# A change to a kernel

A Trainium2 kernel in raw Bass. Each change is traced through the code before it is run; then its result is given, and at the end why.

## The inputs

From the reference program:

~~~python
kernel_name = 'mk_adaln_d1_jaxref_r4_5d569c'
~~~

The reference program's inputs, by name, type and shape:

~~~text
L0_attn_x: float32 [4, 2048, 256]
L0_attn_head_dim_mask: int32 [128]
L0_attn_w_q: float32 [256, 128]
L0_attn_w_k: float32 [256, 128]
L0_attn_w_v: float32 [256, 128]
L0_attn_w_o: float32 [128, 256]
L0_ffn_shared_gate: float32 [512, 256]
L0_ffn_shared_up: float32 [512, 256]
L0_ffn_shared_down: float32 [256, 512]
L0_ffn_gate_w: float32 [8, 256, 512]
L0_ffn_up_w: float32 [8, 256, 512]
L0_ffn_down_w: float32 [8, 512, 256]
L0_ffn_router_w: float32 [8, 256]
L0_ffn_routing_bias: float32 [8]
L0_c: float32 [4, 256]
L0_wmod: float32 [256, 1536]
~~~

## The kernel

This version passes the check below. Parts that the changes do not touch are left out, as marked.

~~~python
from contextlib import ExitStack
from itertools import chain
import numpy as np
import concourse.bass as bass
from concourse import mybir
F32 = mybir.dt.float32
F32R = mybir.dt.float32r
BF16 = mybir.dt.bfloat16
I32 = mybir.dt.int32
U32 = mybir.dt.uint32
ALU = mybir.AluOpType
ACT = mybir.ActivationFunctionType
AX_X = mybir.AxisListType.X
P = 128
# ... lines 15 to 17 left out
def product(pe, out, l_hi, l_lo, r_hi, r_lo, first=True, last=True):
# ... lines 19 to 21 left out
def hold(eng, d, semaphore, value):
    eng.wait_ge(semaphore, value)
    eng.sem_inc(d.passed, 1)
def attention_phase(nc, d, x, cT_in, wmod, wqkv, wo, mask, router_w, router_bias):
    NB, S, H = x.shape
    D = P
    HC = H // P
    NT = S // P
    GQ = 256
    NG = S // GQ
    ALL = NB * NG
    SCALE = float(D) ** -0.5
    PAIR = 1024
    HALF = NT // 2
    RING = 3 * HALF
    QS = NG + 1
    with ExitStack() as ctx:
        sb = lambda n, s, t: ctx.enter_context(nc.sbuf_tensor(n, s, t))
        sem = lambda n: ctx.enter_context(nc.semaphore(n))
# ... lines 41 to 43 left out
        y_bank = ctx.enter_context(nc.psum_tensor("y_bank", [P, 512], F32))
        rows, ident = d.mod_rows, d.ident
        W = d.piece
        region = lambda n, s, t, o: nc.alloc_sbuf_tensor_at(n, s, t, offset=o)
        at = lambda k: d.z_at + 4 * S * k
# ... lines 49 to 52 left out
        at = lambda k: d.w_shared_at + 4 * k
# ... lines 54 to 66 left out
        piece_raw = sb("piece_raw", [P, W], F32)
# ... lines 68 to 70 left out
        assert nc.sbuf_base >= d.h0_at + 4 * (d.steps // len(d.groups) + 3) * d.row
        wo_hi = sb("wo_hi", [P, 2, H], F32R)
        assert nc.sbuf_base >= d.h0_at + 8 * (d.steps // len(d.groups)) * d.row
        XR = sb("XR", [P, 3, 2, H], F32)
# ... lines 75 to 81 left out
        wmod_rows = region("wmod_rows", [P, 2, HC, 512], F32, d.z_at + 4 * S * 5)
        wmod_sb = flat[:, 0:HC * 6 * H].rearrange("p (k n) -> p k n", k=HC)
# ... lines 84 to 89 stand in the diff
        negmax = sb("negmax", [P, 2], F32)
        esum = sb("esum", [P, 2, 2, 2], F32)
        den = sb("den", [P, 2, 2], F32)
        rden = sb("rden", [P, 2, 2], F32)
        pT_hi = sb("pT_hi", [P, RING, GQ], F32R)
        pT_lo = sb("pT_lo", [P, RING, GQ], F32R)
        early_hi = pT_hi[:, 0:NT, :].rearrange("p (m c) q -> p m c q", c=HC)
        early_lo = pT_lo[:, 0:NT, :].rearrange("p (m c) q -> p m c q", c=HC)
        assert nc.sbuf_base <= d.xT_at
        qT_hi = sb("qT_hi", [P, QS, GQ], F32R)
# ... lines 100 to 105 stand in the diff
        x_in = [sem(f"x_in{i}") for i in range(3)]
        xr_in = [sem(f"xr_in{i}") for i in range(3)]
# ... lines 108 to 121 left out
        y_mm, x1_done = sem("y_mm"), sem("x1_done")
# ... lines 123 to 152 left out
        def store(sp, G):
# ... lines 154 to 156 left out
            if G + 3 < ALL:
                sp.wait_ge(d.stats1_done, 2 * G + 2)
# ... lines 159 to 164 left out
        def _(sp):
# ... lines 166 to 169 left out
                sp.dma_start(XS[:, m % 3], x_v[m // NG, :, t:t + 2, :]).then_inc(x_in[m % 3], 16)
            def load_piece(i):
# ... lines 172 to 179 stand in the diff
            chunk(0)
            chunk(1)
# ... lines 182 to 186 left out
            sp.dma_start(d.mod_d.rearrange("o (b k n) -> (o b) k n", b=NB, k=2), row_buf).then_inc(rows_moved, 16)
            sp.wait_ge(rows_moved, 16)
            sp.dma_start(rows[:, :, :],
                         d.mod_d.rearrange("o (b n) -> o b n", b=NB)[:, :, 0:3 * H].to_broadcast([P, NB, 3 * H])
# ... lines 191 to 197 left out
            for G in range(ALL):
# ... lines 199 to 212 left out
                if G == NG * (NB - 1) + 5:
# ... lines 214 to 216 left out
                    sp.dma_start(d.w_shared[:].bitcast(F32), d.w_parts[0].rearrange("p a n -> p (a n)")
                                 ).then_inc(d.shared_ready, 16)
# ... lines 219 to 222 left out
        def _(pool):
            d.set_constants(pool)
            def reciprocal_deviation(m):
                pool.wait_ge(stats_done, 4 * m + 4)
                pool.tensor_scalar(veps[:, m % 3, :], mv[:, m % 3, :, 1], EPS, None, ALU.add).then_inc(rstd_done, 1)
# ... lines 228 to 230 left out
            def normalise(m):
                pool.wait_ge(rstd_done, 2 * m + 2)
                for t in range(2):
                    pool.tensor_scalar(XS[:, m % 3, t, :], XS[:, m % 3, t, :], mv[:, m % 3, t, 0:1],
                                       rstd[:, m % 3, t:t + 1], ALU.subtract, ALU.mult).then_inc(xhat_done, 1)
# ... lines 236 to 240 left out
            def bounded(gate, n):
                pool.tensor_scalar(sign[:], gate, 0.0, 2.0, ALU.is_ge, ALU.mult).then_inc(row_fix, 1)
# ... lines 243 to 245 left out
                pool.tensor_tensor(gate, gate, sign[:], ALU.mult).then_inc(row_fix, 1)
                pool.wait_ge(row_fix, n + 3)
                pool.tensor_scalar(gate, gate, FLOOR, None, ALU.max).then_inc(row_fix, 1)
                pool.wait_ge(row_fix, n + 4)
                pool.tensor_tensor(gate, gate, sign[:], ALU.mult).then_inc(row_fix, 1)
                pool.wait_ge(row_fix, n + 5)
            def output_weights(b):
                if b >= 2:
                    pool.wait_ge(y_mm, NG * (b - 1))
                pool.tensor_tensor(wo_gated[:], wo_masked[:], rows[:, b, 0:H], ALU.mult).then_inc(wo_split, 1)
# ... lines 256 to 269 left out
            pool.tensor_scalar(row_buf[:, 1, 0:H], row_buf[:, 1, 0:H], 1.0, None, ALU.add).then_inc(row_fix, 1)
            reciprocal_deviation(NG + 2)
            normalise(NG + 2)
            rows_low(NG + 1)
            pool.wait_ge(rows_moved, 32)
# ... lines 275 to 283 stand in the diff
                if m > NG + 1:
                    rows_low(m)
# ... lines 286 to 418 left out
        def _(pe):
# ... lines 420 to 535 left out
            def project(G):
# ... lines 537 to 546 left out
                mm.then_inc(y_mm, 1)
# ... lines 548 to 589 left out
        def _(dve):
# ... lines 591 to 597 left out
            def normalise(m):
                dve.wait_ge(rstd_done, 2 * m + 2)
                for t in range(2):
                    dve.tensor_scalar(XS[:, m % 3, t, :], XS[:, m % 3, t, :], mv[:, m % 3, t, 0:1],
                                      rstd[:, m % 3, t:t + 1], ALU.subtract, ALU.mult).then_inc(xhat_done, 1)
# ... lines 603 to 611 left out
            def values_queries_low(m):
# ... lines 613 to 617 left out
                dve.scalar_tensor_tensor(out=lo, in0=vq_home(m)[:, GQ:2 * GQ], scalar=SCALE, in1=hi.bitcast(F32),
                                         op0=ALU.mult, op1=ALU.subtract).then_inc(vq_lo_done, 1)
            def queries_low(m):
                dve.wait_ge(vq_hi_done, 2 * m + 1)
                hi, lo = q_of(m)
                dve.scalar_tensor_tensor(out=lo, in0=vq_home(m)[:, GQ:2 * GQ], scalar=SCALE, in1=hi.bitcast(F32),
                                         op0=ALU.mult, op1=ALU.subtract).then_inc(vq_lo_done, 1)
# ... lines 625 to 631 left out
            dve.tensor_scalar(ce[:], ce[:], 1.0, None, ALU.add).then_inc(silu_c, 1)
# ... lines 633 to 635 left out
            dve.tensor_tensor(cT[:], cT[:], ce[:], ALU.mult).then_inc(silu_c, 1)
# ... lines 637 to 641 left out
            dve.tensor_scalar(mod_cols[:, 1], cols[:, 1], 1.0, None, ALU.add).then_inc(mod_fix, 1)
# ... lines 643 to 653 left out
            dve.tensor_scalar(wo_masked[:], wo_raw, mask_f[:], None, ALU.mult).then_inc(w_split, 1)
# ... lines 655 to 681 left out
            def denominators(G):
                dve.wait_ge(exp_done, 4 * G + 4)
                dve.tensor_reduce(den[:, G % 2, :], esum[:, G % 2, :, :], AX_X, ALU.add).then_inc(den_done, 1)
# ... lines 685 to 689 left out
            def residual(G):
                dve.wait_ge(y_mm, G + 1)
                dve.wait_ge(den_done, 2 * G + 2)
                dve.wait_ge(xr_in[G % 3], 16 * (G // 3 + 1))
                for c in range(2):
                    tile = XR[:, G % 3, c, :]
                    dve.scalar_tensor_tensor(out=tile, in0=y_bank[:, H * c:H * c + H],
                                             scalar=rden[:, G % 2, c:c + 1], in1=tile,
                                             op0=ALU.mult, op1=ALU.add).then_inc(x1_done, 1)
            def residual_statistics(G):
                for c in range(2):
                    dve.wait_ge(x1_done, 2 * G + c + 1)
                    dve.bn_stats(d.stats1[:, 2 * G + c, :], XR[:, G % 3, c, :]).then_inc(d.stats1_done, 1)
# ... lines 703 to 706 left out
            for G in range(ALL):
# ... lines 708 to 717 left out
                for b in range(NB - 1):
                    if G == NG * (b + 1) + 2:
                        dve.wait_ge(d.stats1_done, 2 * NG * (b + 1))
# ... lines 721 to 767 left out
def gated_blocks(ctx, nc, d, tag, count, H, I):
    HC, IC = H // P, I // P
    HALF_IC = IC // 2
    f = Namespace()
    sb = lambda n, s, t: ctx.enter_context(nc.sbuf_tensor(f"{tag}_{n}", s, t))
    sem = lambda n: ctx.enter_context(nc.semaphore(f"{tag}_{n}"))
    f.bank = [ctx.enter_context(nc.psum_tensor(f"{tag}_bank{i}", [P, 512], F32)) for i in range(8)]
    g_bank, u_bank, a_bank, x_bank = f.bank[0:4]
    f.y_bank = f.bank[4:6]
# ... lines 777 to 785 left out
    f.gate_mm, f.up_mm, f.silu_done, f.prod_done = sem("gate_mm"), sem("up_mm"), sem("silu_done"), sem("prod_done")
    f.aT_mm, f.aT_hi_done, f.aT_lo_done = sem("aT_mm"), sem("aT_hi_done"), sem("aT_lo_done")
    f.y_mm, f.y_out = sem("y_mm"), sem("y_out")
    of_two = x_bank[:, 0:2 * HC * P].rearrange("p (c t n) -> p c t n", c=HC, t=2)
# ... lines 790 to 795 left out
    def up_home(k):
        return (u_bank, a_bank)[k % 2]
    def pe_turn_rows(pe, m, columns, rows, ready, value, free=None, taken=0):
        pe.wait_ge(ready, value)
# ... lines 800 to 806 left out
    def pe_turn_two(pe, m, rows, ready, value):
        pe.wait_ge(ready, value)
# ... lines 809 to 814 left out
    def pe_pair_gate_up(pe, m, k, weights, up_free, value, beside=iter(())):
# ... lines 816 to 819 left out
        for out, hi, lo, done in ((g_bank, *weights[0], f.gate_mm), (up_home(k), *weights[1], f.up_mm)):
            if done is f.up_mm and inside(value - 1, count):
                pe.wait_ge(up_free, value)
# ... lines 823 to 835 left out
    def pe_pair_down(pe, t, homes, weights, parts=(0, 1)):
        hi, lo = weights[2]
        for half in parts:
            a_hi, a_lo = aT_home(homes[half])
            for i in range(HALF_IC):
                c = HALF_IC * half + i
                o = 2 * P * i + P * t
                mm = product(pe, f.y_bank[t][:, 0:H], a_hi[:, o:o + P], a_lo[:, o:o + P],
                             hi(c), lo(c), c == 0, c == IC - 1)
        if parts[-1] == 1:
            mm.then_inc(f.y_mm, 1)
    def act_both_high(act, m, k):
        both_high(act, d, x_bank, m, k)
    def act_two_high(act, m, slot):
        act.wait_ge(f.xT_mm, m + 2)
        act.activation(two_rows(xT_hi, slot), of_two, ACT.Copy).then_inc(f.xT_hi_done, 2)
    def act_pair_products_high(act, m, at):
        act.wait_ge(f.prod_done, m + 1)
        act.activation(aT_home(at)[0], prod[:], ACT.Copy).then_inc(f.aT_hi_done, 1)
# ... lines 855 to 867 left out
    def dve_products(dve, m, up):
        dve.wait_ge(f.silu_done, m + 1)
        dve.wait_ge(f.up_mm, m + 1)
        if inside(m - 1, count):
            dve.wait_ge(f.aT_lo_done, m)
        dve.tensor_tensor(prod[:], silu_g[:], up[:, 0:I], ALU.mult).then_inc(f.prod_done, 1)
    f.pair_rows, f.up_home = pair_rows, up_home
    f.pe_turn_rows, f.pe_turn_two = pe_turn_rows, pe_turn_two
    f.pe_pair_gate_up, f.pe_pair_down = pe_pair_gate_up, pe_pair_down
    f.act_both_high, f.act_two_high, f.act_silu = act_both_high, act_two_high, act_silu
    f.act_pair_products_high = act_pair_products_high
    f.dve_both_low, f.dve_two_low, f.dve_products = dve_both_low, dve_two_low, dve_products
# ... lines 880 to 884 left out
    H = d.row - 4
    b = m // d.TB
    return d.mod_rows[:, b:b + d.NB // 2 + 1:d.NB // 2, k * H:k * H + H]
def both_rows(t, k):
    first = k // 2 % 2
    return t[:, first:3:2 - first, :, k % 2, :]
def normalise_rows(act, d, m):
    for part in range(2):
        n = m + d.steps * part
        act.activation(rows_at(d, m)[:, part, :], d.Z[:, d.home(n), :], ACT.Identity, scale=d.rstd[:, n:n + 1],
                       bias=d.offset[:, n:n + 1]).then_inc(d.norm_done, 1)
def scale_rows(dve, d, m):
    dve.wait_ge(d.norm_done, 2 * m + 2)
    dve.tensor_tensor(rows_at(d, m), rows_at(d, m), both_halves(d, m, 2), ALU.mult).then_inc(d.scaled_done, 1)
def shift_rows(dve, d, m):
    dve.wait_ge(d.scaled_done, m + 1)
    dve.tensor_tensor(rows_at(d, m), rows_at(d, m), both_halves(d, m, 1), ALU.add).then_inc(d.rows_ready, 1)
def turn_rows_of(pe, d, bank, m):
    HC = (d.row - 4) // P
# ... lines 904 to 916 left out
def join_statistics(dve, d, b):
# ... lines 918 to 922 left out
    dve.tensor_tensor(both, mean(0), mean(1), ALU.add).then_inc(d.moments, 1)
    dve.tensor_tensor(squares, second(0), second(1), ALU.add).then_inc(d.moments, 1)
    dve.wait_ge(d.moments, 5 * b + 3)
    dve.scalar_tensor_tensor(out=gap, in0=gap, scalar=(d.row - 4) / 4.0, in1=gap,
                             op0=ALU.mult, op1=ALU.mult).then_inc(d.moments, 1)
    dve.wait_ge(d.moments, 5 * b + 4)
    dve.tensor_tensor(squares, squares, gap, ALU.add).then_inc(d.moments, 1)
# ... lines 930 to 936 left out
def offsets(dve, d, first, last):
    tb = slice(d.TB * first, d.TB * last + d.TB)
    dve.wait_ge(d.rstd_done, 2 * last + 2)
    dve.scalar_tensor_tensor(out=d.offset[:, tb], in0=d.mean_sum[:, tb], scalar=-0.5, in1=d.rstd[:, tb],
                             op0=ALU.mult, op1=ALU.mult).then_inc(d.offset_done, 1)
# ... lines 942 to 945 left out
def columns_of(parts, lo_at, o, n):
    return lambda c: parts[:, o + n * c:o + n * c + n], lambda c: parts[:, lo_at + o + n * c:lo_at + o + n * c + n]
def ffn_phase(nc, d, out):
    E, I, W, ROW = d.E, d.I, d.piece, d.row
    H = ROW - 4
    HC, IC = H // P, I // P
    NB, NT, TB = d.NB, d.NT, d.TB
    T = P * NT
    STEPS = d.steps
    ALL = STEPS + d.extra
    B = d.blocks
    NP = d.pairs
    L0 = ALL + 2 * NP
    LATE = NT - ALL
    GROUPS = len(d.groups)
    GS = STEPS // GROUPS
    RING = d.ring
# ... lines 963 to 984 stand in the diff
    with ExitStack() as ctx:
        sb = lambda n, s, t: ctx.enter_context(nc.sbuf_tensor(n, s, t))
        sem = lambda n: ctx.enter_context(nc.semaphore(n))
        f = gated_blocks(ctx, nc, d, "f", L0 + LATE, H, I)
# ... lines 989 to 992 left out
        spare = d.spare
        SLOT = 2 * GS * ROW
        in_slot = lambda ap: ap.rearrange("p (s t h) -> p s t h", s=2, t=GS)
# ... lines 996 to 1005 stand in the diff
        late_norm = of_two(more[:, o:o + 2 * H])
        assert o + 2 * H <= SLOT
        h = more[:, SLOT:SLOT + 4 * ROW].rearrange("p (s t h) -> p s t h", s=2, t=2)
        o = SLOT + 4 * ROW
        y, late_vt = (of_two(more[:, o + 2 * H * k:o + 2 * H * k + 2 * H]) for k in range(2))
        assert o + 4 * H <= 2 * SLOT
        rstd, offset = d.rstd, d.offset
# ... lines 1013 to 1016 left out
        slots = d.w_all[:, 0, 0:SLOTS * C * H].bitcast(F32).rearrange("p (r t h) -> p r t h", r=SLOTS, t=C)
        three = lambda n, t=F32: sb(n, [P, GS, 2, E], t)
# ... lines 1019 to 1022 left out
        slot = rest
# ... lines 1024 to 1033 left out
        PLAN_GROUP = GROUPS - 4
        behind = h_rows[PLAN_GROUP % RING].rearrange("p s t h -> p (s t h)")[:, 0:B * E].rearrange(
# ... lines 1036 to 1041 left out
        free_i = sb("free_i", [1, E], I32)
        x_loaded, gate_loaded = d.x_loaded, sem("s_gate_loaded")
# ... lines 1044 to 1050 stand in the diff
        sent = [sem(f"sent{i}") for i in range(RING)]
        free_known, padded, plan = sem("free_known"), sem("padded"), sem("plan")
# ... lines 1053 to 1055 left out
        y_in = [sem(f"y_in{i}") for i in range(SLOTS)]
        y_sum = [sem(f"y_sum{i}") for i in range(SLOTS)]
        gated_done, out_done, stored = sem("gated"), sem("out_done"), sem("stored")
# ... lines 1059 to 1061 left out
        ROUTE = SCORED + 6
        PLAN = 20 + E - 1
# ... lines 1064 to 1069 stand in the diff
        def at(j):
            return slice(j, j + 1) if isinstance(j, int) else ds(j, 1)
# ... lines 1072 to 1079 left out
        def experts(eng, j):
            at_pack = at(j // 2 if isinstance(j, int) else half(j, 0))
# ... lines 1082 to 1090 left out
        def home(m):
            return m % 3 if m < ALL else (0, 3, 1, 2)[(m - ALL) % 4]
        def step_of(s):
            return STEPS + s if s < d.extra else L0 + s - d.extra
        def single_norm(s):
            return early_norm[:, s % 2, :] if s < d.extra else late_norm[:, s % 2, :]
        def single_vt(s):
            return early_vt[:, s % 2, :] if s < d.extra else late_vt[:, s % 2, :]
        def shared_count(m):
# ... lines 1100 to 1105 stand in the diff
                         .to_broadcast([P, NB, H])).then_inc(gate_loaded, 16)
            for j in range(2):
                for k in range(HC):
                    src = d.mod_d.rearrange("o (b j c p) -> p (o j) c b", b=NB, j=4, c=HC)[:, j + 1, k, :]
                    sp.dma_start(d.mod_cols[:, j, k, :], src, allow_slow_non_contiguous=True).then_inc(gate_loaded, 16)
            for semaphore, value in d.x1_stored:
                sp.wait_ge(semaphore, value)
# ... lines 1113 to 1116 left out
            sp.dma_start(d.x_rows[d.spare_row:d.spare_row + 2 * P * E, :].rearrange("(e p) h -> p e h", p=P),
                         d.pad[:].unsqueeze(1).to_broadcast([P, 2 * E, ROW])).then_inc(padded, 16)
# ... lines 1119 to 1128 stand in the diff
                sp.dma_start(d.x_rows[ds(row, 2 * P), :].rearrange("(e p) h -> p e h", p=P),
                             d.pad[:].unsqueeze(1).to_broadcast([P, 2, ROW])).then_inc(padded, 16)
            for b in range(NB):
                sp.wait_ge(x_loaded[b], 16)
# ... lines 1133 to 1140 stand in the diff
                    end = sp.value_load(d.ends_i[0:1, e - 2:e - 1], min_val=0, max_val=2 * NP)
                    hold(sp, d, f.y_mm, end + ALL)
                for k in range(PIECES):
# ... lines 1144 to 1168 stand in the diff
        def _(pool):
            d.set_tables(pool)
            deviations(pool, d, NB - 1)
            for g, (first, size) in enumerate(d.groups):
                pool.wait_ge(rows_ready, first + size)
                pool.wait_ge(placed, 2 * g + 2)
                for i in range(size):
                    for part in range(2):
                        n = STEPS * part + first + i
                        for k in range(2):
                            pool.indirect_dma_start(
                                d.x_rows, bass.IndirectOffsetOnAxis(ap=place_i[:, k, n:n + 1], axis=0),
                                h_rows[g % RING][:, part, i, :], None).then_inc(sent[g % RING], 16)
            pool.wait_ge(padded, 16 * (E + 1))
            pool.wait_ge(plan, PLAN)
            for i in range(RING):
                pool.wait_ge(sent[i], ONCE * (GROUPS // RING))
# ... lines 1186 to 1203 left out
            load(0, 0)
            load(1, 1)
# ... lines 1206 to 1212 stand in the diff
        @block.scalar
        def _(act):
            def normalise(m):
                if m % TB == 0:
                    act.wait_ge(offset_done, m // TB + 1)
# ... lines 1218 to 1223 stand in the diff
            def normalise_single(s):
                if s >= 2:
                    act.wait_ge(f.xT_mm, step_of(s - 2) + 1)
                n = STEPS + s
                act.activation(single_norm(s), Z[:, d.home(n), :], ACT.Identity, scale=rstd[:, n:n + 1],
                               bias=offset[:, n:n + 1]).then_inc(single_done, 1)
            def single_high(s):
                m = step_of(s)
                b = (STEPS + s) // TB
                act.wait_ge(f.xT_mm, m + 1)
                if s == 0:
                    act.wait_ge(gate_loaded, 80)
# ... lines 1236 to 1242 left out
                act.activation(f.pair_rows(f.xT_hi, m), single_vt(s).rearrange("p (c t) -> p c t", t=P),
                               ACT.Copy).then_inc(f.xT_hi_done, 1)
# ... lines 1245 to 1250 stand in the diff
                    act.wait_ge(d.w_ready, 16 * PIECES * e + 64)
                act.activation(of_half(d.w_cur_hi, n), raw_half(e, n), ACT.Copy).then_inc(w_hi_done, 1)
            for n in range(ALL):
                if n + 3 < STEPS:
                    normalise(n + 3)
                elif n + 3 < ALL:
                    normalise_single(n + 3 - STEPS)
                if n >= 1:
                    f.act_pair_products_high(act, n - 1, home(n - 1))
# ... lines 1260 to 1262 left out
                elif n + 2 < ALL:
# ... lines 1264 to 1277 left out
            def output(j, par, t):
                act.wait_ge(f.y_mm, 2 * j + (ALL + t + 1))
# ... lines 1280 to 1326 left out
        def _(pe):
# ... lines 1328 to 1374 left out
            def down_two(j, par, e):
# ... lines 1376 to 1378 left out
                for t in range(2):
                    if inside(j - 1, NP):
                        pe.wait_ge(y_copied, 2 * j + (t - 1))
                    else:
                        pe.wait_ge(f.y_out, ALL - 1 + t)
                    f.pe_pair_down(pe, t, (home(k), home(k + 1)), (None, None, (columns(2 * W), columns(3 * W))))
            def bank_free(m):
                if m >= L0 and m - 2 < L0:
# ... lines 1387 to 1397 stand in the diff
                if 0 < n < ALL - 2:
                    turn(n + 2)
                elif n + 1 == ALL:
# ... lines 1401 to 1403 left out
                if n % GS == 1 and 1 <= n // GS <= GROUPS:
                    ranks(n // GS - 1)
# ... lines 1406 to 1408 left out
                f.pe_pair_gate_up(pe, n, n, shared_weights, f.prod_done, n - 1,
                                  chain(router(n), [lambda: turn(2)] if n == 0 else []) if routed else iter(()))
# ... lines 1411 to 1416 left out
            def step(j, par):
                if par == 0:
                    who[:] = experts(pe, j)
                last = isinstance(j, int) and j == NP - 1
# ... lines 1421 to 1434 left out
            for i in range(LATE):
                m = L0 + i
                if i + 2 < LATE:
# ... lines 1438 to 1440 left out
                elif i % 2:
                    down_pair(m - 3)
                f.pe_pair_gate_up(pe, m, m, shared_weights, f.prod_done, m - 1)
            last = L0 + LATE - 2
            for k in range(2):
                pe.wait_ge(f.aT_lo_done, last + k + 1)
# ... lines 1447 to 1453 stand in the diff
                scale_rows(dve, d, m)
# ... lines 1455 to 1461 left out
            def add_logits(n):
                dve.wait_ge(logit_turned, n // 2 + 1)
# ... lines 1464 to 1479 stand in the diff
                return h_rows[g % RING][:, :, :, H + j].rearrange("p s t -> p t s")
            three_d = lambda v: v[:, :, :, :].rearrange("p t s e -> p (t s) e")
            two_d = lambda v: v[:, :, :].rearrange("p t s -> p (t s)")
            wide = lambda v: two_d(v).unsqueeze(2).to_broadcast([P, 2 * GS, E])
            codes = d.codes[:].unsqueeze(1).to_broadcast([P, 2 * GS, E])
# ... lines 1485 to 1508 left out
            def scores(g):
                first, size = d.groups[g]
# ... lines 1511 to 1517 left out
            def place(g):
                first, size = d.groups[g]
# ... lines 1520 to 1524 left out
                for k, (pick, to) in enumerate(((pick1, riding(g, 1)), (pick2, place2[:]))):
                    routed(dve.tensor_tensor(three_d(coded), three_d(slot), three_d(pick), ALU.mult))
                    routed(dve.tensor_reduce(to, coded[:], AX_X, ALU.add))
                    dve.tensor_copy(in_group(place_i[:, k, :], first, size), to).then_inc(placed, 1)
# ... lines 1529 to 1541 left out
            def plan_counts():
                dve.wait_ge(sent[PLAN_GROUP % RING], ONCE * (PLAN_GROUP // RING + 1))
# ... lines 1544 to 1586 left out
            def tell(j, par):
# ... lines 1588 to 1590 left out
                rows_of = d.block_rows[:, at(j), :].rearrange("p o t -> p (o t)")
                dve.tensor_tensor(is_first[:, par, :], ride[:, par, :, 1], rows_of, ALU.is_equal).then_inc(told, 1)
                dve.wait_ge(told, 4 * j + 1)
                dve.scalar_tensor_tensor(out=goes_to[:, par, :], in0=is_first[:, par, :], scalar=-float(T),
                                         in1=ride[:, par, :, 0], op0=ALU.mult, op1=ALU.add).then_inc(told, 1)
                dve.tensor_tensor(score[:, par, :], is_first[:, par, :], ride[:, par, :, 3], ALU.mult).then_inc(told, 1)
                dve.wait_ge(told, 4 * j + 3)
                dve.tensor_tensor(score[:, par, :], score[:, par, :], ride[:, par, :, 2], ALU.add).then_inc(told, 1)
            def split_low(j, n, e):
                dve.wait_ge(w_hi_done, 2 * j + n + 1)
# ... lines 1601 to 1625 stand in the diff
            d.last_statistics()
            dve.wait_ge(d.stats1_done, NT)
            join_statistics(dve, d, NB - 1)
            for n in range(ALL):
                if n == 2:
# ... lines 1631 to 1638 stand in the diff
                    shared_out(n - 3)
                if n >= 1:
                    f.dve_pair_products_low(dve, n - 1, home(n - 1))
                if n + 2 < STEPS:
                    f.dve_both_low(dve, n + 2, n + 2)
                elif n + 2 < ALL:
                    single_low(n + 2 - STEPS)
                elif n + 1 == ALL:
# ... lines 1647 to 1649 left out
                if n == STEPS + 1:
                    dve.tensor_copy(free_i[:], base[0:1, GROUPS, :]).then_inc(free_known, 1)
                f.dve_products(dve, n, f.up_home(n))
# ... lines 1653 to 1669 left out
            def step(j, par):
                if par == 0:
                    who[:] = experts(dve, j)
                first = isinstance(j, int) and j == 0
# ... lines 1674 to 1680 stand in the diff
                    split_low(j, 1, who[1 + par])
                if inside(j + 1, NP):
# ... lines 1683 to 1685 left out
                f.dve_pair_products_low(dve, m, home(k))
# ... lines 1687 to 1690 left out
                tell(j, par)
                if inside(j + 1, NP):
# ... lines 1693 to 1726 stand in the diff
    d.minus_half = sb("minus_half", [P, 16], F32)
    d.before = sb("before", [P, P], BF16)
# ... lines 1729 to 1753 left out
        H = d.row - 4
# ... lines 1755 to 1768 left out
def layer(nc, x, mask, cT_in, wmod, wqkv, wo, shared_gate, shared_up, shared_down, router_w, router_bias,
          gate_w, up_w, down_w, out):
    d = Namespace()
    NB, S, H = x.shape
    E = router_w.shape[2]
    T = NB * S
    TOP = 2
    d.NB, d.NT, d.E = NB, T // P, E
# ... lines 1777 to 1782 left out
    I = shared_gate.shape[2]
    d.piece = H * I // P
    d.row = H + 4
    d.TB = S // P
# ... lines 1787 to 1791 left out
    d.groups = [(n, chunk) for n in range(0, d.steps, chunk)]
    d.x1 = nc.dram_tensor("x1", (T, H), F32, kind="Internal").ap()
# ... lines 1794 to 1802 stand in the diff
        sb = lambda n, s, t: ctx.enter_context(nc.sbuf_tensor(n, s, t))
        sem = lambda n: ctx.enter_context(nc.semaphore(n))
        d.mod_rows = sb("mod_rows", [P, NB, 3 * H], F32)
        d.stats1 = sb("stats1", [P, T // P, 6], F32)
        d.mean_gap, d.mean_sum, d.squares, d.rstd, d.offset = (
# ... lines 1808 to 1810 left out
        d.stats1_done = sem("stats1_done")
# ... lines 1812 to 1814 left out
        d.shared_ready = sem("shared_ready")
# ... lines 1816 to 1826 left out
        d.w_shared = nc.alloc_sbuf_tensor_at("w_shared", [P, 6 * d.piece], F32R, offset=d.w_shared_at)
        d.first_half = (0, NB // 2)
        batches = [b + NB // 2 * k for b in range(NB // 2) for k in range(2)]
        d.home = lambda n: d.TB * batches.index(n // d.TB) + n % d.TB
# ... lines 1831 to 1836 left out
        d.GS = d.steps // len(d.groups)
        slot = 2 * d.GS * d.row
        d.h0_at = base + 16 * d.piece
        d.xT_at = base + 87040
        h0 = nc.alloc_sbuf_tensor_at("h0_rows", [P, slot], F32, offset=d.h0_at)
        d.h_rows = [h0[:, 0:slot].rearrange("p (s t h) -> p s t h", s=2, t=d.GS)]
        d.xT_hi, d.xT_lo = (nc.alloc_sbuf_tensor_at(n, [P, 3, H // P, 2, P], F32R, offset=d.xT_at + 24 * H * k)
                            for k, n in enumerate(("xT_hi", "xT_lo")))
        d.norm_done, d.scaled_done, d.rows_ready = sem("norm_done"), sem("scaled_done"), sem("rows_ready")
        d.xT_mm, d.xT_hi_done, d.xT_lo_done = sem("xT_mm"), sem("xT_hi_done"), sem("xT_lo_done")
        attention_phase(nc, d, x, cT_in, wmod, wqkv, wo, mask, router_w, router_bias)
        W = d.piece
        sb("w_block", [P, 12 * W], F32)
        at = nc.sbuf_base - 48 * W
        assert at == base
# ... lines 1852 to 1857 stand in the diff
        d.more_at = nc.sbuf_base - 8 * slot
        d.consts.numbers = sb("numbers", [P, d.blocks], F32)
        d.consts.own_rows = sb("own_rows", [P, d.pairs, 2], F32)
        d.tokens = sb("tokens", [P, d.NT], F32)
# ... lines 1862 to 1865 left out
        d.I = I
        ffn_phase(nc, d, out.rearrange("b (p t) h -> b p t h", p=P))
def kernel(**inputs):
# ... lines 1869 to 1872 left out
    H = a["wmod"].shape[0]
    E, _, I = a["ffn_gate_w"].shape
# ... lines 1875 to 1901 left out
~~~

## The check

Each version is built for the chip and then run in the instruction-level simulator with its race detector on. The run must end, and the outputs must be finite and agree with the reference within bounds. A version can fail by a data race, a semaphore race, a deadlock, NaN or inf, wrong values, a read of memory that it has not written, or a refusal by the build. The simulator fills memory that was never written with NaN and refuses most reads of bytes that still belong to an earlier tile. The race detector takes semaphore waits and drains, with what follows from them, as order. Queue order serves between TensorE's matmuls and transposes, except in the row-tile case below; on another engine it does not order a compute instruction's write after an earlier compute instruction's read, whatever the distance. It also counts as data races, when nothing orders them, two engines on one PSUM bank and 32-partition quadrant, reads included; two matmuls from different row tiles of one tiling mode into one bank and quadrant; and two Pool instructions in which different Q7 cores both read or both write the same 16 partitions, the cores being counted from each operand's start partition. A wait on an engine's compute instruction covers its earlier compute instructions. Most reads of SBUF or PSUM bytes last written under another tensor's name are refused, padding included.

## Change 1, to the kernel above

~~~diff
--- before.py
+++ after.py
@@ -84,6 +84,7 @@
         w_raw = flat[:, HC * 6 * H:HC * (6 * H + 3 * D)].rearrange("p (k n) -> p k n", k=HC)
         wo_raw = flat[:, HC * (6 * H + 3 * D):HC * (6 * H + 3 * D) + H]
         row_buf = XR[0:NB, :, :, :].rearrange("p a t h -> p (a t h)")[:, 0:4 * H].rearrange("p (k n) -> p k n", k=2)
+        gate_row = sb("gate_row", [P, H], F32)
         oT_hi = sb("oT_hi", [P, GQ], F32R)
         oT_lo = sb("oT_lo", [P, GQ], F32R)
         bmax = sb("bmax", [P, 2, 3], F32)
@@ -100,6 +101,13 @@
         qT_lo = sb("qT_lo", [P, QS, GQ], F32R)
         assert nc.sbuf_base >= d.xT_at + 48 * H
         PIECES = len(d.matrices)
+        FIRST_GATED = 2
+        def of_gated(i):
+            return FIRST_GATED <= i < FIRST_GATED + NB
+        def loads_up_to(i):
+            return 16 * sum(2 if of_gated(k) else 1 for k in range(i + 1))
+        def splits_up_to(i):
+            return sum(3 if of_gated(k) else 2 for k in range(i + 1))
         piece_in, piece_split, piece_out = sem("piece_in"), sem("piece_split"), sem("piece_out")
         c_loaded, cols_loaded, rows_loaded = sem("c_loaded"), sem("cols_loaded"), sem("rows_loaded")
         w_loaded, wo_loaded = sem("w_loaded"), sem("wo_loaded")
@@ -172,8 +180,11 @@
                 if i:
                     sp.wait_ge(piece_out, 32 * i)
                 sp.dma_start(piece_raw[:], d.matrices[i]).then_inc(piece_in, 16)
+                if of_gated(i):
+                    gate = d.mod_d.rearrange("o (b n) -> o b n", b=NB)[:, i - FIRST_GATED, 3 * H:4 * H]
+                    sp.dma_start(gate_row[:], gate.to_broadcast([P, H])).then_inc(piece_in, 16)
             def store_piece(i):
-                sp.wait_ge(piece_split, 2 * i + 2)
+                sp.wait_ge(piece_split, splits_up_to(i))
                 o = W * (i % 3)
                 for part, src in enumerate((piece_hi[:].bitcast(F32), piece_raw[:])):
                     sp.dma_start(d.w_parts[i // 3, :, part, o:o + W], src).then_inc(piece_out, 16)
@@ -275,9 +286,14 @@
             pool.wait_ge(w_split, 4)
             output_weights(0)
             def split_piece(i):
-                pool.wait_ge(piece_in, 16 * i + 16)
+                pool.wait_ge(piece_in, loads_up_to(i))
+                if of_gated(i):
+                    by_chunk = piece_raw[:].rearrange("p (c h) -> p c h", h=H)
+                    pool.tensor_tensor(by_chunk, by_chunk, gate_row[:].unsqueeze(1).to_broadcast([P, W // H, H]),
+                                       ALU.mult).then_inc(piece_split, 1)
+                    pool.wait_ge(piece_split, splits_up_to(i) - 2)
                 pool.tensor_copy(piece_hi[:], piece_raw[:]).then_inc(piece_split, 1)
-                pool.wait_ge(piece_split, 2 * i + 1)
+                pool.wait_ge(piece_split, splits_up_to(i) - 1)
                 pool.tensor_tensor(piece_raw[:].bitcast(F32R), piece_raw[:], piece_hi[:].bitcast(F32),
                                    ALU.subtract).then_inc(piece_split, 1)
             for m in range(NG + 1, ALL):
@@ -963,22 +979,12 @@
     C = 2
     CHUNKS = NT // C
     SLOTS = 8
-    FIRST = 4
-    chunk_order, chunks_of = [], []
-    resting = iter(range((ALL + FIRST) // C))
+    chunks_of, k = [], 0
     for i in range(LATE):
-        chunks_of.append([])
-        goal = len(chunk_order) + (0 if i < 4 else 1 if i % 2 and i > 9 else 2)
-        if i >= FIRST + 4 and i % 2 == 0:
-            chunks_of[i].append((ALL + i - 4) // C)
-        while len(chunk_order) + len(chunks_of[i]) < goal:
-            chunks_of[i].append(next(resting))
-        first = len(chunk_order)
-        chunk_order += chunks_of[i]
-        chunks_of[i] = list(range(first, len(chunk_order)))
-    assert len(chunk_order) == CHUNKS - 2
-    chunk_order += [CHUNKS - 1, CHUNKS - 2]
-    assert sorted(chunk_order) == list(range(CHUNKS))
+        n = 0 if i < 4 else 1 if i % 2 and 9 < i < LATE - 3 else 2
+        chunks_of.append(range(k, k + n))
+        k += n
+    assert k == CHUNKS
     PIECE = I
     PIECES = 4 * W // PIECE
     Z, rows = d.Z, d.mod_rows
@@ -996,10 +1002,9 @@
         of_two = lambda ap: ap.rearrange("p (a n) -> p a n", a=2)
         more, more_at = d.more, d.more_at
         h_rows = d.h_rows = [d.h_rows[0]] + [in_slot(part[:, o:o + SLOT])
-                                             for part, o in ((spare, 4 * W), (more, 0), (more, SLOT))]
-        early_norm, early_vt, early_gys = (of_two(spare[:, SLOT + 2 * H * k:SLOT + 2 * H * k + 2 * H]) for k in range(3))
-        assert SLOT + 6 * H <= 4 * W
-        gys = [early_gys, of_two(more[:, 0:2 * H])]
+                                             for part, o in ((spare, SLOT + 4 * H), (more, 0), (more, SLOT))]
+        early_norm, early_vt = (of_two(spare[:, SLOT + 2 * H * k:SLOT + 2 * H * k + 2 * H]) for k in range(2))
+        assert 2 * SLOT + 4 * H + 2 * W <= 8 * W
         f.fourth = [nc.alloc_sbuf_tensor_at(n, [P, I], F32R, offset=more_at + 4 * (2 * H + I * k))
                     for k, n in enumerate(("aT_hi3", "aT_lo3"))]
         o = 2 * H + 2 * I
@@ -1044,7 +1049,6 @@
         router_split, offset_done = d.router_split, d.offset_done
         norm_done, scaled_done, rows_ready = d.norm_done, d.scaled_done, d.rows_ready
         single_done, vt_done = sem("single_done"), sem("f_vt_done")
-        gy_done = sem("gy_done")
         logit_mm, logit_copied, logit_turned = sem("logit_mm"), sem("logit_copied"), sem("logit_turned")
         logit_done, prob_done = sem("logit_done"), sem("prob_done")
         route, rank_mm, placed = sem("route"), sem("rank_mm"), sem("placed")
@@ -1064,6 +1068,7 @@
         ONCE = 16 * 2 * 2 * GS
         LOG_E = E.bit_length() - 1
         shared_weights = [columns_of(d.w_shared, 3 * W, W * k, n) for k, n in enumerate((I, I, H))]
+        other_down = columns_of(d.w_down, W, 0, H)
         y_v = d.y_rows[0:2 * T, :].rearrange("(k p t) h -> k p t h", k=2, p=P)
         half = lambda j, par: j // 2 if isinstance(j, int) else (j - par) // 2
         SPLIT_AT = STEPS + 7
@@ -1100,6 +1105,8 @@
             return m + 1 if m < ALL else ALL + m - L0 + 1
         def tile_of(m):
             return m if m < ALL else m - 2 * NP
+        def batch_of(m):
+            return tile_of(m) // TB
         @block.sync
         def _(sp):
             sp.dma_start(rows[:, :, 0:H], d.mod_d.rearrange("o (b n) -> o b n", b=NB)[:, :, 3 * H:4 * H]
@@ -1119,10 +1126,22 @@
             def load_weights(e, k, n):
                 o = n * k
                 part, at_w = (o // W) % 2, o % W
-                src = d.raw[e][part] if o < 2 * W else d.w_parts[(3 + e) // 3, :, part, W * ((3 + e) % 3):W * ((3 + e) % 3) + W]
+                i = d.first_down + e
+                src = d.raw[e][part] if o < 2 * W else d.w_parts[i // 3, :, part, W * (i % 3):W * (i % 3) + W]
                 sp.dma_start(d.w_all[:, e % 2, o:o + n].bitcast(F32), src[:, at_w:at_w + n]).then_inc(d.w_ready, 16)
+            def load_down(b):
+                i = 2 + b
+                if b % 2:
+                    to = d.w_down[:].rearrange("p (a n) -> p a n", a=2)
+                else:
+                    to = d.w_shared[:].rearrange("p (a n) -> p a n", a=2)[:, :, 2 * W:3 * W]
+                sp.dma_start(to.bitcast(F32), d.w_parts[i // 3, :, :, W * (i % 3):W * (i % 3) + W]
+                             ).then_inc(d.shared_ready, 16)
             for k in range(4):
                 load_weights(0, k, W)
+            load_down(1)
+            sp.wait_ge(f.y_mm, TB)
+            load_down(2)
             sp.wait_ge(free_known, 1)
             for e in range(E):
                 row = sp.value_load(free_i[0:1, e:e + 1], min_val=0, max_val=d.all_rows - 2 * P)
@@ -1133,8 +1152,9 @@
             sp.wait_ge(gate_loaded, 80)
             sp.wait_ge(plan, PLAN)
             sp.wait_ge(f.xT_mm, ALL)
-            sp.wait_ge(gy_done, ALL)
-            sp.wait_ge(sent[0], ONCE * (GROUPS // RING))
+            sp.wait_ge(f.y_out, ALL)
+            for i in range(2):
+                sp.wait_ge(sent[i], ONCE * (GROUPS // RING))
             sp.wait_ge(d.w_ready, 64)
             for e in range(1, E):
                 if e >= 2:
@@ -1144,25 +1164,27 @@
                     load_weights(e, k, PIECE)
                     sp.wait_ge(d.w_ready, 16 * (PIECES * (e - 1) + k + 1) + 64)
             def load(k):
-                n = C * chunk_order[k]
+                n = C * k
                 sp.dma_start(slots[:, k % SLOTS], y_v[0, :, n:n + C, :]).then_inc(y_in[k % SLOTS], 16)
+            sp.wait_ge(f.up_mm, L0)
+            load_down(3)
             sp.wait_ge(f.y_mm, L0)
             for t in range(2):
                 sp.wait_ge(y_sent[t], 16 * NP)
             for k in range(SLOTS):
                 load(k)
-            for k in range(CHUNKS):
-                if k == CHUNKS - 2:
-                    continue
+            for k in range(CHUNKS - 1):
+                n = C * k
                 sp.wait_ge(out_done, k + 1)
-                n = C * chunk_order[k]
+                sp.wait_ge(f.y_out, max(ALL, n + C))
                 sp.dma_start(out[n // TB, :, n % TB:n % TB + C, :], Z[:, d.home(n):d.home(n) + C, :]
                              ).then_inc(stored, 16)
                 if k + SLOTS < CHUNKS:
                     load(k + SLOTS)
-            n = C * chunk_order[CHUNKS - 2]
+            n = C * (CHUNKS - 1)
+            sp.wait_ge(out_done, CHUNKS)
             for t in range(C):
-                sp.wait_ge(gy_done, ALL + FIRST + t + 1)
+                sp.wait_ge(f.y_out, n + t + 1)
                 sp.dma_start(out[n // TB, :, n % TB + t, :], Z[:, d.home(n + t), :]).then_inc(stored, 16)
             sp.wait_ge(stored, 16 * (CHUNKS - 1 + C))
         @block.gpsimd
@@ -1206,7 +1228,7 @@
             pairs(pool, step)
             scatter(NP - 1, (NP - 1) % 2)
             for k in range(CHUNKS):
-                n = C * chunk_order[k]
+                n = C * k
                 pool.wait_ge(y_in[k % SLOTS], 16 * (k // SLOTS + 1))
                 pool.dma_start(slots[:, k % SLOTS], y_v[1, :, n:n + C, :], accum_op=ALU.add
                                ).then_inc(y_sum[k % SLOTS], 16)
@@ -1218,6 +1240,9 @@
                     for k in (m // TB, m // TB + NB // 2):
                         act.wait_ge(x_loaded[k], 16)
                 g = m // GS
+                if m == GS:
+                    for semaphore, value in d.x1_stored:
+                        act.wait_ge(semaphore, value)
                 if m % GS == 0 and g >= RING:
                     act.wait_ge(sent[g % RING], ONCE * (g // RING))
                 normalise_rows(act, d, m)
@@ -1245,6 +1270,7 @@
             def split_high(j, n, e):
                 if isinstance(e, int):
                     act.wait_ge(sent[1], ONCE * (GROUPS // RING))
+                    act.wait_ge(f.y_mm, 2 * TB)
                     act.wait_ge(d.w_ready, 64)
                 else:
                     act.wait_ge(f.up_mm, 2 * j + (ALL + n - 1))
@@ -1387,11 +1413,15 @@
                     pe.wait_ge(y_copied, m - ALL - 1)
                 elif m >= 2:
                     pe.wait_ge(f.y_out, shared_count(m - 2))
+            def shared_of(m):
+                return shared_weights[0:2] + [other_down if batch_of(m) % 2 else shared_weights[2]]
             def down_pair(m):
                 pe.wait_ge(f.aT_lo_done, m + 2)
+                if tile_of(m) % TB == 0:
+                    pe.wait_ge(d.shared_ready, 16 * batch_of(m) + 16)
                 for t in range(2):
                     bank_free(m + t)
-                    f.pe_pair_down(pe, t, (home(m), home(m + 1)), shared_weights)
+                    f.pe_pair_down(pe, t, (home(m), home(m + 1)), shared_of(m))
             pe.wait_ge(router_split, 2)
             pe.wait_ge(d.shared_ready, 16)
             for n in range(ALL):
@@ -1447,7 +1477,7 @@
                 for t in range(2):
                     if k == 0:
                         bank_free(last + t)
-                    f.pe_pair_down(pe, t, (home(last), home(last + 1)), shared_weights, (k,))
+                    f.pe_pair_down(pe, t, (home(last), home(last + 1)), shared_of(last), (k,))
         @block.vector
         def _(dve):
             def scale(m):
@@ -1464,16 +1494,14 @@
                 parts = l_bank[:, 0:8 * E].rearrange("p (q k e) -> p q e k", k=2, e=E)
                 pair = logits[:, n % GS:n % GS + 2, :, :].rearrange("p t s e -> p (t s) e")
                 dve.tensor_reduce(pair, parts, AX_X, ALU.add).then_inc(logit_done, 1)
-            def gated(m):
+            chunks_added = []
+            def shared_out(m):
                 dve.wait_ge(f.y_mm, m + 1)
-                if m == 0:
-                    dve.wait_ge(gate_loaded, 80)
-                dve.tensor_tensor(gys[m >= L0][:, m % 2, :], f.y_bank[m % 2][:, 0:H], rows[:, tile_of(m) // TB, 0:H],
-                                  ALU.mult).then_inc(f.y_out, 1)
-            def shared_out(m):
-                dve.wait_ge(f.y_out, shared_count(m))
+                k = tile_of(m) // C
+                if k in chunks_added:
+                    dve.wait_ge(out_done, k + 1)
                 z = Z[:, d.home(tile_of(m)), :]
-                dve.tensor_tensor(z, gys[m >= L0][:, m % 2, :], z, ALU.add).then_inc(gy_done, 1)
+                dve.tensor_tensor(z, f.y_bank[m % 2][:, 0:H], z, ALU.add).then_inc(f.y_out, 1)
             def in_group(t, first, size):
                 return t.rearrange("p (s t) -> p t s", s=2)[:, first:first + size]
             def riding(g, j):
@@ -1601,25 +1629,18 @@
                 dve.tensor_tensor(of_half(d.w_cur_lo, n), raw_half(e, n), of_half(d.w_cur_hi, n).bitcast(F32),
                                   ALU.subtract).then_inc(w_lo_done, 1)
             def gate_chunk(k):
+                if k == 0:
+                    dve.wait_ge(gate_loaded, 80)
                 dve.wait_ge(y_sum[k % SLOTS], 16 * (k // SLOTS + 1))
-                c = chunk_order[k]
-                if ALL + FIRST <= C * c < NT - C:
-                    dve.wait_ge(f.y_out, shared_count(L0 + C * c + C - 1 - ALL))
-                gate = rows[:, C * c // TB, 0:H].unsqueeze(1).to_broadcast([P, C, H])
+                gate = rows[:, C * k // TB, 0:H].unsqueeze(1).to_broadcast([P, C, H])
                 dve.tensor_tensor(slots[:, k % SLOTS], slots[:, k % SLOTS], gate, ALU.mult).then_inc(gated_done, 1)
-            def output_chunk(k):
-                n = C * chunk_order[k]
+            def output_chunk(k, tiles_added):
+                n = C * k
                 own = Z[:, d.home(n):d.home(n) + C, :]
-                dve.wait_ge(gy_done, min(ALL + FIRST, max(ALL, n + C)))
+                dve.wait_ge(f.y_out, min(tiles_added, n + C))
                 dve.wait_ge(gated_done, k + 1)
                 dve.tensor_tensor(own, own, slots[:, k % SLOTS], ALU.add).then_inc(out_done, 1)
-            def add_late(i):
-                k = chunk_order.index((ALL + i) // C)
-                m = L0 + i
-                dve.wait_ge(f.y_mm, m + 1)
-                dve.wait_ge(y_sum[k % SLOTS], 16 * (k // SLOTS + 1))
-                part = slots[:, k % SLOTS, (ALL + i) % C, :]
-                dve.tensor_tensor(part, f.y_bank[m % 2][:, 0:H], part, ALU.add).then_inc(f.y_out, 1)
+                chunks_added.append(k)
             dve.tensor_copy(base[:, 0, :], d.first_row[:, 0:E]).then_inc(d.base_set, 1)
             scale(2)
             shift(2)
@@ -1631,8 +1652,6 @@
                     offsets(dve, d, NB - 1, NB - 1)
                 if n + 3 < STEPS:
                     scale(n + 3)
-                if n >= 3:
-                    gated(n - 3)
                 if n + 3 < STEPS:
                     shift(n + 3)
                 if n >= 3:
@@ -1674,7 +1693,6 @@
                 (m, k), (m1, k1) = (place_of(j, par, n) for n in range(2))
                 f.dve_pair_products_low(dve, m - 1, home(ALL - 1) if first else home(k + 3))
                 if first:
-                    gated(ALL - 3)
                     shared_out(ALL - 3)
                 f.dve_products(dve, m, f.up_home(k))
                 if inside(j - 1, NP):
@@ -1693,34 +1711,25 @@
                     rides(j + 1, 1 - par)
                 if first:
                     for t in range(2):
-                        gated(ALL - 2 + t)
                         shared_out(ALL - 2 + t)
                 f.dve_products(dve, m1, f.up_home(k1))
             pairs(dve, step)
             for i in range(LATE):
                 m = L0 + i
-                if 3 <= i < 3 + FIRST:
-                    gated(m - 3)
+                if i >= 3:
                     shared_out(m - 3)
-                elif i >= 3:
-                    add_late(i - 3)
                 f.dve_pair_products_low(dve, m - 1, home(m - 1))
                 if i + 2 < LATE:
                     single_low(d.extra + i + 2)
-                f.dve_products(dve, m, f.up_home(m))
+                if i < LATE - 1:
+                    f.dve_products(dve, m, f.up_home(m))
                 for k in chunks_of[i]:
                     gate_chunk(k)
-                    output_chunk(k)
+                    output_chunk(k, ALL + max(0, i - 2))
             last = L0 + LATE - 1
-            gate_chunk(CHUNKS - 2)
-            output_chunk(CHUNKS - 2)
+            f.dve_products(dve, last, f.up_home(last))
             f.dve_pair_products_low(dve, last, home(last))
-            add_late(LATE - 3)
-            gate_chunk(CHUNKS - 1)
-            output_chunk(CHUNKS - 1)
-            for m in (last - 1, last):
-                gated(m)
-                dve.wait_ge(out_done, CHUNKS - 1)
+            for m in range(last - 2, last + 1):
                 shared_out(m)
 def constants(nc, d, sb, sem, E, NBLK):
     d.ident = sb("ident", [P, P], F32)
@@ -1794,9 +1803,10 @@
     d.x_rows = nc.dram_tensor("x_rows", (d.all_rows, d.row), F32, kind="Internal").ap()
     d.mod_d = nc.dram_tensor("mod_d", (1, NB * 4 * H), F32, kind="Internal").ap()
     d.y_rows = nc.dram_tensor("y_rows", (TOP * T + P, H), F32, kind="Internal").ap()
-    d.w_parts = nc.dram_tensor("w_parts", ((E + 5) // 3, P, 2, 3 * d.piece), F32, kind="Internal").ap()
+    d.first_down = 2 + NB
+    d.w_parts = nc.dram_tensor("w_parts", ((d.first_down + E + 2) // 3, P, 2, 3 * d.piece), F32, kind="Internal").ap()
     one_row = lambda a: a.rearrange("p a b -> p (a b)")
-    d.matrices = [one_row(a) for a in (shared_gate, shared_up, shared_down)]
+    d.matrices = [one_row(a) for a in (shared_gate, shared_up) + NB * (shared_down,)]
     d.matrices += [one_row(down_w[e]) for e in range(E)]
     d.raw = [[one_row(a[e]) for a in (gate_w, up_w)] for e in range(E)]
     with ExitStack() as ctx:
@@ -1852,6 +1862,7 @@
         d.w_all = nc.alloc_sbuf_tensor_at("w_all", [P, 2, 4 * W], F32R, offset=at)
         d.w_cur_hi, d.w_cur_lo = (nc.alloc_sbuf_tensor_at(n, [P, 2 * H // P, I], F32R, offset=at + 8 * W * k)
                                   for k, n in ((4, "w_cur_hi"), (5, "w_cur_lo")))
+        d.w_down = nc.alloc_sbuf_tensor_at("w_down", [P, 2 * W], F32R, offset=at + 16 * W + 4 * (2 * slot + 4 * H))
         d.spare = nc.alloc_sbuf_tensor_at("spare_rows", [P, 8 * W], F32, offset=at + 16 * W)
         d.mod_cols = sb("mod_cols1", [P, 2, H // P, NB], F32)
         d.more = sb("more_rows", [P, 2 * slot], F32)
~~~

### Trace

1. The hunks in order.
- Attention buffers: new `gate_row` [P,H] F32; helpers `loads_up_to` and `splits_up_to`.
- SP `load_piece`: a second DMA on `piece_in` for pieces 2 to NB+1. `store_piece` waits on the new split counts.
- Pool `split_piece`: an added in-place multiply on `piece_raw`.
- FFN constants: `chunk_order` is removed and chunks run in order.
- `h_rows[1]` moves to SLOT+4H inside `spare`; `early_gys` and `gys` go; `gy_done` goes.
- `other_down` over `w_down`, and `batch_of`.
- SP: `load_down(1)`, a wait on `f.y_mm`, `load_down(2)`, later `load_down(3)`, all on `d.shared_ready`. Waits become `f.y_out` and `sent[0..1]`.
- Output stores wait on `f.y_out`. Act gains waits at m == GS and in `split_high`.
- PE `down_pair` waits on `shared_ready` per batch and picks weights per batch.
- DVE: `gated` and `add_late` go; `shared_out` adds PSUM straight into Z.
- `layer`: `first_down`, a larger `w_parts`, four shared-down pieces, and `w_down`.

2. Sizes. `y_bank` holds 2H = 512 columns, so H = 256 and row = 260. With I = 512, W = 1024. `o + 2 * H <= SLOT` needs 4H + 2I = 2048, which GS = 4 (SLOT = 2080) meets. Taking S = 2048 gives TB = 16, and NB = 4 gives NT = 64, CHUNKS = 32. The old count (18 trips of 2, minus 6) gives 30 = CHUNKS-2 at LATE = 22. The new one gives 36 minus 4 (i = 11, 13, 15, 17), which is 32. So ALL = 42 and `assert k == CHUNKS` holds.

3. Piece counts. Does the Pool wait match? For i = 0: loads 16, splits 2. For i = 2: loads 16+16+32 = 64, splits 7. The multiply brings `piece_split` to 5, and the wait is 7-2 = 5. The copy brings 6, and the wait is 6. The subtraction brings 7, and `store_piece` waits for 7. For i = 5: loads 160, splits 16. Both DMAs of a piece must land to reach the value, and the next piece is issued only after `piece_out` 32*i. That also keeps `gate_row` from being overwritten while Pool reads it. The operands are all SBUF, legal for Pool. Counts close.

4. The gate row in DRAM. `mod_d` is stored with `rows_moved`, and SP waits for 16. The loop that calls `load_piece(2)` is left out, so its place after that wait cannot be traced. `gate_row` takes 1024 bytes below `assert nc.sbuf_base <= d.xT_at`; the total cannot be formed from the printed lines.

5. The regions in `spare`, in floats: `h_rows[0]` 0..2080, early norm and vt 2080..3104, `h_rows[1]` 3104..5184, `w_down` 5184..7232, under 8192. `w_all[:,1]` is 0..4096, `w_cur_hi` 4096..6144, `w_cur_lo` 6144..8192. Can expert 1's load strike `h_rows[1]`? SP now waits for `sent[0]` and `sent[1]`. Can `split_high(0)` strike `w_down` while batch 1 reads it? Act waits `f.y_mm, 2 * TB` = 32, so tiles 16..31 are finished. `load_down(3)` comes after `f.up_mm, L0`, so the last routed gate/up matmuls have read `w_cur`. These overlaps close, and each reader uses the name its DMA wrote.

6. Output order. At i, `shared_out` has run through tile ALL+i-3, so `tiles_added` = 40+i for i >= 3. At i = 4 chunks 0 and 1 wait for y_out 2 and 4. At i = 21, chunks 30 and 31 wait for min(61, 62) = 61 and min(61, 64) = 61. Tiles 61, 62 and 63 are added after the loop, each behind its `out_done`. SP stores chunks 0 to 30 only after `out_done` reaches k+1 and `f.y_out` reaches max(42, n+2), hence both additions, and chunk 31 tile by tile, at `f.y_out` 63 and 64. Does the ring stall? Chunk 31 needs the store of chunk 23, y_out 48, and DVE has passed 61. No stall.

7. Bank reuse. `bank_free` uses `f.y_out, shared_count(m - 2)`, and `f.y_out` now rises on the instruction that reads the bank and writes Z. It covers the same PSUM read, so the bank is free when PE passes.

8. Now `shared_ready`. The attention phase's DMA gives 16. SP then issues `load_down(1)`, does `sp.wait_ge(f.y_mm, TB)`, and issues `load_down(2)`. Both raise `d.shared_ready` by 16. PE in `down_pair(16)` does `pe.wait_ge(d.shared_ready, 16 * batch_of(m) + 16)`, which is 32, and reads `w_down`, which of these two loads only `load_down(1)` writes. Must `load_down(1)` be complete before `load_down(2)` starts?

9. The test: `f.y_mm >= 16` says tile 15's down product is done. The PE work before it has passed only the waits for 16 on `shared_ready`; the wait for 32 stands after tile 15, at tile 16. So the `y_mm` wait carries no completion of `load_down(1)`. SP itself has no wait for `shared_ready` 32 between the two loads, and the hunk prints those adjacent lines whole. Both DMAs may therefore be in flight when PE waits for 32.

10. The Trainium skill's DMA page says that completion is not FIFO per issuing engine, and that two DMAs in flight sharing one semaphore let a wait pass on the later DMA's increments before the earlier one has landed. Here 16 plus part of the increments of each load can meet 32 with `w_down` unfinished. By contrast, `load_weights` for e >= 1 waits on `d.w_ready` after each piece, and `piece_in` is waited for its full sum.

11. Is the same true of 48 and 64? `load_down(3)` waits for `f.up_mm, L0`. Tile 32's down product already waited for 48, and the routed phase follows it on PE, so by then 1 and 2 are complete. Only the wait for 32 is ambiguous. In simulated time `load_down(1)` would probably land long before tile 16, so the values would come out right; the ambiguity is in the order, independent of schedule.

12. Weighing: counts, regions and chunk order close. Left open are the hidden `load_piece` schedule and the SBUF assert. The finding on every schedule is that PE's wait for `shared_ready` 32 can be met by increments of either `load_down(1)` or `load_down(2)`, which nothing orders. The missing data order on `w_down` follows from the same place, but the semaphore form is expected to be reported first. The forecast is a semaphore race.

Verdict before the run: it fails with a semaphore race (chance of passing: 12 in 100).

### Result

The version failed with a data race.

~~~text
RaceCondition: Single-core race (core 0)
WRITE(spare_rows_9004) without proper synchronization with prior op READ(XR) which is DVE instruction #957, but this WRITE is only synchronized with DVE instructions through #953.
Prior Instruction I-16264 : DVE BNStats wait:S[x1_done]>=64 out=[dt.float32@stats1_set+378:[[384, 128], [1, 6]]] in=[dt.float32@XR_set+768:[[1536, 128], [1, 256]]]  update:S[stats1_done]++1
Current Instruction I-10300 : ACT Activation wait:S[x1_out2]>=160 out=[dt.float32@spare_rows_9004_set+3104:[[8192, 128], [1, 256]]] in=[dt.float32@Z_49_set+1024:[[16384, 128], [1, 256]], dt.float32@offset1_set+4:[[64, 128], [1, 1]], dt.float32@rstd1_set+4:[[64, 128], [1, 1]], 0] func=ActivationFunctionType.Identity  update:S[norm_done]++1
~~~

## Trying a fix

The message: ACT's `normalise_rows` at m = 4 writes `spare_rows` from 3104, the new home of `h_rows[1]`, over `XR`. Its prior is DVE's last `bn_stats` (#957, `x1_done` 64, entry 63), reading `XR` at 768, group 31, c = 1. The shift to `SLOT + 4 * H` sets it off. The waits added at `m == GS` on `d.x1_stored` cover DMAs issued after `x1_done`; `residual_statistics` reads beside them, so they do not cover #957. ACT needs `d.stats1_done` at NT = 64, waited at that same place, before the slot's first write. Steps 8 to 10 hold too: `load_down(2)` needs a wait for 32 before it. Before `load_down(1)` the patch adds an SP wait for 16 in the same way, which keeps its increments behind the 16 that PE's first wait counts.

~~~diff
--- before.py
+++ after.py
@@ -1140,5 +1140,7 @@
             for k in range(4):
                 load_weights(0, k, W)
+            sp.wait_ge(d.shared_ready, 16)
             load_down(1)
+            sp.wait_ge(d.shared_ready, 32)
             sp.wait_ge(f.y_mm, TB)
             load_down(2)
@@ -1244,4 +1246,5 @@
                     for semaphore, value in d.x1_stored:
                         act.wait_ge(semaphore, value)
+                    act.wait_ge(d.stats1_done, NT)
                 if m % GS == 0 and g >= RING:
                     act.wait_ge(sent[g % RING], ONCE * (g // RING))
~~~

The 64th `stats1_done` follows the last read of `XR`. DVE reaches it after `scale(2)` and `shift(2)`, which need only rows 0 to 2, so ACT waiting at row 4 closes no cycle. Both SP waits name DMAs already issued and keep each later increment behind the counted ones. No space changes. The remaining risk is another attention buffer, such as `gate_row`, under the moved slot or `w_down`, or an ordering fault later in the run. Chance of passing: 71 in 100.

The patched version passed the check.

The run confirms that the three waits together pass; no run tested the ACT wait or either SP wait alone, and the patched version was not run on a chip. The patch cures the data race and gives up only overlap: ACT's row 4 waits for the last statistics, `load_down(1)` for the first load on `d.shared_ready`, and `load_down(2)` for `load_down(1)`. For `shared_ready`, a separate semaphore for each load would also serve. The body of `d.last_statistics` is left out, so the printed lines alone do not show that DVE reaches count 64 without row 4. The run does, since it ended with ACT's wait in front of that row.

## Why change 1 failed

The deciding rule, from the Trainium skill's overview, is that the engines are independent and are ordered only by semaphores. A wait for the stores of a buffer orders the stores and what they waited for, not a second reader that runs beside them.

Before the change, position protected these lines. The overlap puts the start of `XR` at float 2591 of `spare` or lower, so the tile that the last statistics read ends below float 3616, and `h_rows[1]` began at 4096. A chip is exposed too: an early Activation write would corrupt the last tile's statistics.

The trace in hindsight. Step 5 went wrong. It laid out the regions of `spare` against other FFN tenants only and closed with "These overlaps close". It did not ask which attention tensors lie under the new address, nor why the change adds the `d.x1_stored` waits at `m == GS`. The assert of `8 * (d.steps // len(d.groups)) * d.row` bytes just before `XR = sb("XR", [P, 3, 2, H], F32)` puts `XR` at float 2080 or later, and a start near that bound reaches past 3104. `residual_statistics` shows DVE reading it with a semaphore of its own.

Step 12 repeated the error of step 5 when it said that the regions close, and put the `shared_ready` ambiguity first. Steps 8 to 10 hold on the printed lines, but the run stopped on another fault, and no run shows the check's report of this one. The attention phase's load of `d.w_shared` and `load_down(1)` raise the same semaphore too, and the patched version puts an SP wait between them as well. An increment that a wait did not count is safe when it is ordered after the wait or after the increments that the wait counted. The patched version supplies the second for PE's waits for 16 and 32.

To carry over. When a change moves a buffer within reused SBUF, list every earlier-phase tensor under the new address and every reader and writer of it. A wait for the DMA stores of a buffer does not cover another engine's read of it, unless the stores themselves are ordered after that read.
